# A change to a kernel

A Trainium2 kernel in raw Bass. Each change is traced through the code before it is run; then its result is given, and at the end why.

## The inputs

From the reference program:

~~~python
kernel_name = 'mk_seq_postln_d1_jaxref_r8_f908d2'
_drawn_inputs = setup_inputs
def setup_inputs(seed: int=0):
    np.random.seed(seed)
    _w = jnp.asarray
    def _L0_attn_setup():
        import jax, jax.numpy as jnp
        import numpy as np
        B, S, H, N, D = (2, 256, 128, 16, 64)
        PAD = -30000.0
        key = jax.random.key(seed)
        kx, kqkv, kout, krpe = jax.random.split(key, 4)
        x = jax.random.normal(kx, (B, S, H), jnp.float32)
        qkv = jax.random.normal(kqkv, (H, 3, N, D), jnp.float32) * H ** (-0.5)
        out_w = jax.random.normal(kout, (N, D, H), jnp.float32) * (N * D) ** (-0.5)
        rpe_bias = jax.random.normal(krpe, (N, S), jnp.float32) * 0.02
        return {'x': x, 'qkv': qkv, 'out_w': out_w, 'rpe_bias': rpe_bias}
    _L0_attn_in = _L0_attn_setup()
    def _L0_ffn_setup():
        import jax, jax.numpy as jnp
        import numpy as np
        DIM = 128
        def _reference_tuple_inner(x, W_r, W_k, W_v, mu_r, mu_k):
            B, T, C = x.shape
            x_prev = jnp.concatenate([jnp.zeros((B, 1, C), x.dtype), x[:, :-1, :]], axis=1)
            xr = mu_r * x + (1.0 - mu_r) * x_prev
            xk = mu_k * x + (1.0 - mu_k) * x_prev
            r = jax.nn.sigmoid(jnp.einsum('btc,dc->btd', xr, W_r))
            k = jnp.einsum('btc,dc->btd', xk, W_k)
            k_act = jnp.square(jax.nn.relu(k))
            out = r * jnp.einsum('btc,dc->btd', k_act, W_v)
            new_state = x[:, -1, :]
            return (out, new_state)
        key = jax.random.key(seed)
        ks = jax.random.split(key, 6)
        B, T, C = (8, 256, DIM)
        x = jax.random.normal(ks[0], (B, T, C), dtype=jnp.float32)
        s = 1.0 / np.sqrt(C)
        W_r = jax.random.uniform(ks[1], (C, C), jnp.float32, -s, s)
        W_k = jax.random.uniform(ks[2], (C, C), jnp.float32, -s, s)
        W_v = jax.random.uniform(ks[3], (C, C), jnp.float32, -s, s)
        mu_r = jax.random.uniform(ks[4], (C,), jnp.float32)
        mu_k = jax.random.uniform(ks[5], (C,), jnp.float32)
        return {'x': x, 'W_r': W_r, 'W_k': W_k, 'W_v': W_v, 'mu_r': mu_r, 'mu_k': mu_k}
    _L0_ffn_in = _L0_ffn_setup()
    _d = {'L0_attn_x': _L0_attn_in['x'], 'L0_attn_qkv': _L0_attn_in['qkv'], 'L0_attn_out_w': _L0_attn_in['out_w'], 'L0_attn_rpe_bias': _L0_attn_in['rpe_bias'], 'L0_ffn_W_r': _L0_ffn_in['W_r'], 'L0_ffn_W_k': _L0_ffn_in['W_k'], 'L0_ffn_W_v': _L0_ffn_in['W_v'], 'L0_ffn_mu_r': _L0_ffn_in['mu_r'], 'L0_ffn_mu_k': _L0_ffn_in['mu_k']}
    _x0 = _d['L0_attn_x']
    _d['L0_attn_x'] = jax.random.normal(jax.random.fold_in(jax.random.key(seed), 1), (4, 1024, 128), dtype=_x0.dtype)
    del _x0
    return _d
def setup_inputs(seed=0):
    import zlib
    import numpy as np
    out = dict(_drawn_inputs(seed))
    spreads = {}
    factors = {'L0_attn_rpe_bias': 6.542, 'L0_ffn_W_r': 3.161, 'L0_ffn_mu_r': 6.247}
    for name, (base, spread) in spreads.items():
        noise = np.random.default_rng([zlib.crc32(name.encode()), seed]).standard_normal(out[name].shape)
        drawn = base * np.exp(spread * noise) if base else spread * noise
        out[name] = jnp.asarray(drawn.astype(out[name].dtype))
    for name, factor in factors.items():
        out[name] = (out[name] * factor).astype(out[name].dtype)
    return out
~~~

## The kernel

This version passes the check below. Parts that the changes do not touch are left out, as marked.

~~~python
import concourse.bass as bass
# ... lines 2 to 8 stand in the diff
HEADS, D, SPAN = 16, 64, 256
P = 128
PAIRS = HEADS // 2
PAIR_STEPS = BATCH * PAIRS
TILES = SEQ // P
GROUP = 4
# ... lines 15 to 25 stand in the diff
def bank_list():
    out = []
    for r, (_, i) in enumerate(ROWS):
        for b0 in range(0, i + 1, 4):
            out.append((r, b0, min(4, i + 1 - b0)))
    return out
# ... lines 32 to 39 stand in the diff
    return next(k for k in range(1, NROWS)
# ... lines 41 to 72 stand in the diff
    qkv_pairs = qkv.rearrange("c m (r h) d -> r c m (h d)", h=2)
    wo_pairs = out_w.rearrange("(r h) d c -> (h d) r c", h=2)
    with ExitStack() as ctx:
        def sb(name, shape, dt=F32):
            return ctx.enter_context(nc.sbuf_tensor(name, shape, dt))
        def ps(name, shape):
            return ctx.enter_context(nc.psum_tensor(name, shape, F32))
        def sem(name):
            return ctx.enter_context(nc.semaphore(name))
        ident = sb("ident", [P, P])
        wo = sb("wo", [P, PAIRS, C])
        w_t = sb("w_t", [P, 3, C])
# ... lines 85 to 95 stand in the diff
        total = sb("total", [P, NROWS])
        inv = sb("inv", [P, NROWS])
        inv_t = [sb(f"inv_t{g}", [2 * GROUP, P]) for g in range(2)]
        inv_all = [sb(f"inv_all{g}", [P, GROUP * P]) for g in range(2)]
        pt = [[sb(f"pt{h}{g}", [P, GROUP * (g + 1), GROUP * P]) for g in range(2)] for h in range(2)]
# ... lines 101 to 105 left out
        x1 = sb("x1", [P, C])
        x1_t = sb("x1_t", [P, 1 + SEQ])
        shift = sb("shift", [P, 2, P])
        xr_t = sb("xr_t", [P, P])
        xk_t = sb("xk_t", [P, P])
        gate1, k_act, y2 = xr_t, xk_t, y1
        y3, gate = shift[:, 0, :], shift[:, 1, :]
        stats = sb("stats", [P, 2, 6])
# ... lines 114 to 128 stand in the diff
        above = pt[1][0][:, 0:2, 0:SPAN]
        w_raw = pt[1][1][:, 0, 0:3 * C].rearrange("p (a c) -> p a c", a=3)
        seq_sb = x1_t[0:HEADS, 1:1 + 4 * P]
        ps_rows = ps("ps_rows", [P, 2 * SEQ])
        ps_s = [ps_rows[:, SEQ * k:SEQ * k + SEQ] for k in range(2)]
        ps_t = [ps(f"ps_t{k}", [P, 4 * P]) for k in range(2)]
        ps_o = ps("ps_o", [P, GROUP * P])
        ps_m = ps("ps_m", [P, 4 * P])
# ... lines 137 to 140 left out
        s_xt = sem("xt_copied")
        s_wt = sem("wt_copied")
        s_rpe_t = sem("rpe_t")
# ... lines 144 to 160 stand in the diff
        s_exp = sem("exped")
        s_inv = sem("inverted")
# ... lines 163 to 175 left out
        s_x1t = sem("x1_t_ready")
        s_sig = sem("exp_gate")
        s_store = sem("stored")
        last = {k: sem(f"last_{k}") for k in (
            "x_loaded", "mix_loaded", "out_projected", "pair_projected", "part1", "y1", "stats1", "mv1", "ln1",
            "rstd1", "x1", "x1_transposed", "x1_t", "shifted", "xrk", "rk_projected", "relu_k", "k_squared", "gate", "log_gate",
            "v_projected", "y2", "y3", "stats2", "mv2", "ln2", "rstd2", "out", "stored")}
        def drive(step):
            for n in range(PAIR_STEPS):
                step(n, prev=n > 0, tile_too=n >= TILE_LAG, more=n + 1 < PAIR_STEPS)
        def proj_bank(m, c):
            if m == 0:
                return (ps_m[:, :], ps_o[:, :], ps_s[1][:, 0:512], ps_s[1][:, 512:])[c % 4]
# ... lines 189 to 198 stand in the diff
            if slot + LEAD < NROWS:
                return [(n, slot + LEAD)]
            return [(n + 1, slot + LEAD - NROWS)] if more else []
        block = ctx.enter_context(nc.Block())
        @block.sync
        def _(sp):
            sp.dma_start(rpe_in, rpe).then_inc(s_in_rpe, 16)
# ... lines 206 to 249 stand in the diff
            def store_inverse(n, g):
                sp.wait_ge(s_inv_t[g], n + 1)
# ... lines 252 to 260 left out
            def tile_loads(e):
                sp.wait_ge(s_chain, CH * e + 1)
                sp.dma_start(x_res[:, :], x_rows[e * P:e * P + P, :]).then_inc(s_xres, 16)
                for g in range(2):
                    sp.wait_ge(s_mix_d[g], 16 * PAIRS * (e // TILES + 1) + 16)
                tiles = mix_d.rearrange("(b r) d (t s) -> b t d r s", r=PAIRS, s=P)
                sp.dma_start(mix_tile[:, :, :], tiles[e // TILES, e % TILES, :, :, :]).then_inc(s_mixt, 16)
            def tile_store(e):
                sp.wait_ge(s_chain, CH * e + 2 * CH)
                sp.dma_start(out_rows[e * P:e * P + P, :], o_tile[:, :]).then_inc(s_store, 16)
            def load_mix_last(first, end):
# ... lines 272 to 278 stand in the diff
                if more:
                    load_table(n + 1)
                if n + 2 < PAIR_STEPS:
# ... lines 282 to 295 stand in the diff
                    load_mix_last(0, PAIRS - 2)
                store_inverse(n, 0)
# ... lines 298 to 315 stand in the diff
            spread_inverse(PAIR_STEPS - 1, 1)
            tile_store(PAIR_STEPS - TILE_LAG)
            for w in range(TILES // WIDE):
# ... lines 319 to 322 left out
            sp.wait_ge(last["stored"], 16 * TILES // WIDE)
            sp.wait_ge(s_store, 16 * (BATCH - 1) * TILES + 16)
        @block.gpsimd
        def _(pool):
            pool.memset(ident[:, :], 0.0).then_inc(s_const, 1)
# ... lines 328 to 334 left out
            for a in range(2):
                pool.memset(table[a][:, :, NEAR:], 0.0).then_inc(s_zero, 1)
            pool.memset(x1_t[:, 0:1], 0.0).then_inc(s_zero, 1)
            pool.memset(eps[:, :], EPS).then_inc(s_zero, 1)
            pool.memset(one[:, :], 1.0).then_inc(s_zero, 1)
            for w in range(TILES // WIDE):
                cols = columns(w)
# ... lines 342 to 345 left out
        def _(act):
# ... lines 347 to 349 left out
            act.dma_start(w_cur[1][:, :, :], qkv_pairs[1, :, :, :]).then_inc(s_w[1], 16)
            for a, m in enumerate((mu_r, mu_k)):
                act.dma_start(mu[:, a:a + 1], m.rearrange("(c a) -> c a", a=1)).then_inc(s_in_mu, 16)
# ... lines 353 to 371 stand in the diff
                        act.wait_ge(s_pv, 2 * m)
                    nc.scalar.activation(v_pair[m % 2][:, half, :],
                                         proj_bank(m, c).rearrange("p (t d) -> p t d", d=P), ACT.Copy).then_inc(s_v, 1)
            def exps(n, r):
                width = P * (ROWS[r][1] + 1)
                act.wait_ge(s_biased, NROWS * n + r + 3)
                if n > 0 and r % (2 * GROUP) == 0:
                    act.wait_ge(s_inv, 2 * n - 1 + r // (2 * GROUP))
                row = prob[:, r % PSLOTS, 0:width]
                nc.scalar.activation(row, row, ACT.Exp, bias=low[:, r:r + 1], scale=-1.0,
                                     accum_out=total[:, r:r + 1]).then_inc(s_exp, 1)
            def evacuate(n, k, tile_too):
                r, b0, nb = BANKS[k]
# ... lines 385 to 396 stand in the diff
                    nc.scalar.activation(inv_t[1][:, :], ps_t[k % 2][0:2 * GROUP, 3 * P:], ACT.Copy).then_inc(s_inv_t[1], 1)
                nc.scalar.activation(pt[h][g][:, b0:b0 + nb, P * (i % GROUP):P * (i % GROUP) + P],
                                     ps_t[k % 2][:, 0:nb * P].rearrange("p (b s) -> p b s", s=P),
                                     ACT.Copy).then_inc(s_ev[1], 1)
            def tile_step(n, slot):
                e = n - TILE_LAG
                for which, at in ((0, LN1_RSTD), (1, LN2_RSTD)):
                    if slot == at:
                        act.wait_ge(s_chain, CH * (e + 1) + (3 if which == 0 else 12))
                        nc.scalar.activation(lnv[:, which:which + 1], mv[:, which, 1:2], ACT.Ln,
                                             bias=eps[:, 0:1]).then_inc(s_ln, 1)
                        act.wait_ge(s_ln, 2 * e + which + 1)
                        nc.scalar.activation(rstd[:, which:which + 1], lnv[:, which:which + 1], ACT.Exp,
                                             scale=-0.5).then_inc(s_rstd, 1)
                if slot == RK_PROJ:
                    act.wait_ge(s_e6, e + 1)
# ... lines 413 to 419 stand in the diff
            project(0, 2)
            project(0, 3)
# ... lines 422 to 440 left out
            def ln_rstd(which, w):
                tiles = slice(WIDE * w, WIDE * (w + 1))
                act.wait_ge(last[f"mv{which + 1}"], w + 1)
                nc.scalar.activation(lnv_l[:, which, tiles], mv_l[:, which, tiles, 1], ACT.Ln, bias=eps[:, 0:1])\
                    .then_inc(last[f"ln{which + 1}"], 1)
                act.wait_ge(last[f"ln{which + 1}"], w + 1)
                nc.scalar.activation(rstd_l[:, which, tiles], lnv_l[:, which, tiles], ACT.Exp, scale=-0.5)\
                    .then_inc(last[f"rstd{which + 1}"], 1)
            def copy_x1(w):
                cols = columns(w)
                act.wait_ge(s_chain, CH * ((BATCH - 1) * TILES) + 6)
                act.wait_ge(last["x1_transposed"], w + 1)
                nc.scalar.activation(x1_t[:, 1 + cols.start:1 + cols.stop], ps_s[1][:, cols], ACT.Copy)\
                    .then_inc(last["x1_t"], 1)
            def relu_and_gate(w):
                cols = columns(w)
                act.wait_ge(last["rk_projected"], w + 1)
                nc.scalar.activation(k_l[:, cols], ps_t[w][:, :], ACT.Relu).then_inc(last["relu_k"], 1)
                nc.scalar.activation(gate_l[:, cols], ps_s[0][:, cols], ACT.Abs).then_inc(last["gate"], 1)
                act.wait_ge(last["gate"], 4 * w + 1)
                nc.scalar.activation(gate_l[:, cols], gate_l[:, cols], ACT.Exp, scale=-1.0).then_inc(last["gate"], 1)
# ... lines 462 to 465 left out
                nc.scalar.activation(gate_l[:, cols], gate_l[:, cols], ACT.Exp).then_inc(last["gate"], 1)
# ... lines 467 to 469 left out
            at = 1 + (TILES - 1) * P
            nc.scalar.activation(x1_t[:, at:at + P], ps_m[:, 0:P], ACT.Copy).then_inc(s_x1t, 1)
# ... lines 472 to 481 left out
        def _(dve):
            dve.sem_inc(s_biased, 2)
# ... lines 484 to 490 left out
            nc.vector.memset(seq_sb[:, 0:P - 1], MASKED).then_inc(s_seq, 1)
            nc.vector.memset(seq_sb[:, P - 1 + SPAN:], 0.0).then_inc(s_seq, 1)
# ... lines 493 to 509 stand in the diff
                if i % GROUP == 0:
                    dve.wait_ge(s_table[n % 2][h], 16 * (n // 2) + 16)
                before = (r - PSLOTS) % NROWS
                dve.wait_ge(s_tr, NBANKS * (n if before > r else n + 1) + sum(b[0] <= before for b in BANKS))
                dve.wait_ge(s_score, NROWS * n + r + 1)
                nc.vector.tensor_tensor_reduce(prob[:, r % PSLOTS, 0:width],
                                               ps_rows[:, score_at(r):score_at(r) + width],
                                               table[n % 2][:, h, 0:width][:, ::-1], 1.0, 3.0e38, ALU.add, ALU.min,
                                               low[:, r:r + 1]).then_inc(s_biased, 1)
            def invert(n, g):
                rows = slice(2 * GROUP * g, 2 * GROUP * (g + 1))
# ... lines 521 to 534 stand in the diff
                        dve.wait_ge(s_inv_d[0], 16 * n)
                    nc.vector.tensor_copy(inv_t[0][:, :], ps_t[k % 2][0:2 * GROUP, 3 * P:]).then_inc(s_inv_t[0], 1)
                nc.vector.tensor_copy(pt[h][g][:, b0:b0 + nb, P * (i % GROUP):P * (i % GROUP) + P],
                                      ps_t[k % 2][:, 0:nb * P].rearrange("p (b s) -> p b s", s=P)).then_inc(s_ev[0], 1)
            def store_mix(n, g):
# ... lines 540 to 542 left out
                nc.vector.tensor_tensor(mix_sb[g][:, :], ps_o[:, :], inv_all[g][:, :], ALU.mult).then_inc(s_o, 1)
            def tile_step(n, slot):
                e = n - TILE_LAG
                def link(ins, k):
                    ins.then_inc(s_chain, 1)
                    dve.wait_ge(s_chain, CH * (e + 1) + k)
                if slot == OUT_PROJ:
                    dve.wait_ge(s_e1, e + 1)
                    dve.wait_ge(s_xres, 16 * e + 16)
                    link(nc.vector.tensor_tensor(y1[:, :], ps_m[:, 0:C], x_res[:, :], ALU.add), 1)
                    link(nc.vector.bn_stats(stats[:, 0, :], y1[:, :]), 2)
                    nc.vector.bn_aggr(mv[:, 0, :], stats[:, 0, :]).then_inc(s_chain, 1)
                if slot == LN1:
                    dve.wait_ge(s_rstd, 2 * e + 1)
                    nc.vector.tensor_scalar(x1[:, :], y1[:, :], mv[:, 0, 0:1], rstd[:, 0:1],
                                            ALU.subtract, ALU.mult).then_inc(s_chain, 1)
                if slot == SHIFT:
                    dve.wait_ge(s_x1t, e + 1)
                    at = e % TILES * P
                    for a in range(2):
                        ins = nc.vector.tensor_scalar(shift[:, a, :], x1_t[:, at:at + P], mu[:, 2 + a:3 + a], None,
                                                      ALU.mult)
                    link(ins, 5)
                    for a, dst in enumerate((xr_t, xk_t)):
                        ins = nc.vector.scalar_tensor_tensor(out=dst[:, :], in0=x1_t[:, 1 + at:1 + at + P], scalar=mu[:, a:a + 1],
                                                             in1=shift[:, a, :], op0=ALU.mult, op1=ALU.add)
                    ins.then_inc(s_chain, 1)
                if slot == RK_PROJ:
                    dve.wait_ge(s_sig, e + 1)
                    nc.vector.tensor_tensor(k_act[:, :], k_act[:, :], k_act[:, :], ALU.mult)
                    nc.vector.tensor_scalar(gate1[:, :], gate, 1.0, None, ALU.add).then_inc(s_chain, 1)
                if slot == GATE:
                    dve.wait_ge(s_chain, CH * (e + 1) + 7)
                    nc.vector.reciprocal(gate, gate1[:, :]).then_inc(s_chain, 1)
                if slot == V_PROJ:
                    dve.wait_ge(s_e8, e + 1)
                    dve.wait_ge(s_chain, CH * (e + 1) + 8)
                    link(nc.vector.tensor_tensor(y2[:, :], ps_m[:, 0:C], gate, ALU.mult), 9)
                    link(nc.vector.tensor_tensor(y3, y2[:, :], x1[:, :], ALU.add), 10)
                    link(nc.vector.bn_stats(stats[:, 1, :], y3), 11)
                    nc.vector.bn_aggr(mv[:, 1, :], stats[:, 1, :]).then_inc(s_chain, 1)
                if slot == LN2:
                    dve.wait_ge(s_rstd, 2 * e + 2)
# ... lines 586 to 593 stand in the diff
            nc.vector.tensor_copy(w_t[:, :, :], ps_t[0][:, 0:3 * P].rearrange("p (a n) -> p a n", a=3)).then_inc(s_wt, 1)
            dve.wait_ge(s_in_mu, 32)
            nc.vector.tensor_scalar(mu[:, 2:4], mu[:, 0:2], -1.0, 1.0, ALU.mult, ALU.add).then_inc(s_mu, 1)
            def empty_banks(n, slot):
                for k in range(NBANKS):
                    if BANKS[k][0] == slot and EVACUATOR[k] == "0":
# ... lines 600 to 620 stand in the diff
                cols = columns(w)
# ... lines 622 to 628 stand in the diff
            def norm_stats(which, w, y):
                for t in each(w):
                    ins = nc.vector.bn_stats(stats_l[:, which, t, :], y[:, P * t:P * t + P])
                ins.then_inc(last[f"stats{which + 1}"], 1)
                dve.wait_ge(last[f"stats{which + 1}"], w + 1)
                for t in each(w):
                    ins = nc.vector.bn_aggr(mv_l[:, which, t, :], stats_l[:, which, t, :])
                ins.then_inc(last[f"mv{which + 1}"], 1)
            def normed(which, w, y, dst, done):
                dve.wait_ge(last[f"rstd{which + 1}"], w + 1)
# ... lines 639 to 642 left out
                ins.then_inc(done, 1)
            def add_last_pair(w):
                cols = columns(w)
# ... lines 646 to 651 left out
            def shift_tokens(w):
                cols = columns(w)
                dve.wait_ge(last["x1_t"], w + 1)
# ... lines 655 to 663 left out
            def log_gate(w):
                cols = columns(w)
# ... lines 666 to 669 left out
            def gated_sum(w):
                cols = columns(w)
# ... lines 672 to 703 left out
        def _(pe):
            pe.wait_ge(s_const, 2)
            pe.wait_ge(s_in_rpe, 16)
            for a in range(2):
                ins = nc.tensor.transpose(ps_t[0][:, HEADS * a:HEADS * a + HEADS],
                                          pt[0][0][0:HEADS, 0, P * a:P * a + P], ident[0:HEADS, 0:HEADS])
            ins.then_inc(s_rpe_t, 1)
            def transpose_x(b, first=0, end=TILES):
# ... lines 712 to 718 stand in the diff
                    ins = nc.tensor.transpose(ps_s[0][:, P * t:P * t + P], x_in[:, TILES * b + t, :], ident[:, :])
                ins.then_inc(s_setup_t, 1)
            transpose_x(0, 0, GROUP)
            transpose_x(0, GROUP, TILES)
            pe.wait_ge(s_rpe_t, 2)
            pe.wait_ge(s_const, 4)
            for a in range(2):
                ins = nc.tensor.matmul(ps_t[1][0:HEADS, 0:SPAN], rpe_t[:, a, :], above[:, a, :],
                                       start=(a == 0), stop=(a == 1))
# ... lines 728 to 734 stand in the diff
                if matmuls in (0, 1):
                    pe.wait_ge(s_chain, CH * (e + matmuls) + (9 if matmuls == 0 else 1))
                elif matmuls == 2:
# ... lines 738 to 740 left out
            def project(m, c, tile_too):
                if c == 0:
# ... lines 743 to 752 stand in the diff
                    wait_chunk(m, c - 4)
                if tile_too:
# ... lines 755 to 786 stand in the diff
                    _, b0, nb = BANKS[k]
                    engine = int(EVACUATOR[k - 2])
                    pe.wait_ge(s_ev[engine], EVACUATED[engine] * (n + (k >= 2)) + evacuated(engine, (k - 2) % NBANKS))
                    for b in range(nb):
                        at = P * (b0 + b)
                        ins = nc.tensor.transpose(ps_t[k % 2][:, P * b:P * b + P], prob[:, r % PSLOTS, at:at + P],
                                                  ident[:, :])
                    if k in INV_BANK:
                        g = INV_BANK.index(k)
                        pe.wait_ge(s_inv, 2 * n + g + 1)
                        ins = nc.tensor.transpose(ps_t[k % 2][0:2 * GROUP, 3 * P:],
# ... lines 798 to 804 stand in the diff
                    pe.wait_ge(s_v, 2 * n + 2)
                    for which in range(2):
                        last_bank = max(k for k in range(NBANKS) if ROWS[BANKS[k][0]][1] < GROUP * (g + 1))
                        pe.wait_ge(s_ev[which], EVACUATED[which] * (n + 1) + evacuated(which, last_bank))
                    pe.wait_ge(s_o, 2 * n + g + 1)
                final = GROUP * (g + 1) - 1
                for j in range(first, end):
                    c0 = P * max(0, j - GROUP * g)
# ... lines 813 to 817 left out
            def tile_step(n, slot, more=False):
                e = n - TILE_LAG
                if more and slot in TILE_MATMULS:
                    wait_chunk(n + 1, sum(at <= slot for at in PROJ_SLOTS) - 1)
                if slot in TILE_MATMULS:
                    wait_tile(e, TILE_MATMULS.index(slot))
                if slot == OUT_PROJ:
                    pe.wait_ge(s_mixt, 16 * e + 16)
                    for p in range(PAIRS):
                        ins = nc.tensor.matmul(ps_m[:, 0:C], mix_tile[:, p, :], wo[:, p, :],
                                               start=(p == 0), stop=(p == PAIRS - 1))
                    ins.then_inc(s_e1, 1)
                if slot == RK_PROJ:
                    pe.wait_ge(s_chain, CH * (e + 1) + 6)
                    nc.tensor.matmul(ps_m[:, 0:P], xr_t[:, :], w_t[:, 0, :], start=True, stop=True)
                    nc.tensor.matmul(ps_m[:, P:2 * P], w_t[:, 1, :], xk_t[:, :], start=True, stop=True)\
                        .then_inc(s_e6, 1)
                if slot == V_PROJ:
                    pe.wait_ge(s_chain, CH * (e + 1) + 7)
                    nc.tensor.matmul(ps_m[:, 0:C], k_act[:, :], w_t[:, 2, :], start=True, stop=True).then_inc(s_e8, 1)
# ... lines 838 to 842 left out
            project(0, 2, False)
            project(0, 3, False)
# ... lines 845 to 852 stand in the diff
            pe.wait_ge(s_in_w, 64)
            for a in range(3):
                ins = nc.tensor.transpose(ps_t[0][:, P * a:P * a + P], w_raw[:, a, :], ident[:, :])
            ins.then_inc(s_wt, 1)
# ... lines 857 to 864 stand in the diff
                        tile_step(n, slot, more)
                    if prev and slot in MIX_FAR:
                        at = GROUP * MIX_FAR.index(slot)
                        mix(n - 1, 1, at, at + GROUP)
                    if slot == MIX_NEAR:
                        mix(n, 0, 0, GROUP)
                    transpose(n, slot, tile_too)
            drive(step)
# ... lines 873 to 879 stand in the diff
                pe.wait_ge(s_o, 2 * (PAIR_STEPS - 1) + w + 2)
                for t in range(WIDE):
                    ins = nc.tensor.matmul(ps_s[1][:, P * (WIDE * w + t):P * (WIDE * w + t) + P],
                                           mix_sb[w][:, P * t:P * t + P], wo[:, PAIRS - 1, :], start=True, stop=True)
                ins.then_inc(last["pair_projected"], 1)
            def transpose_x1(w):
                pe.wait_ge(last["x1"], w + 1)
# ... lines 887 to 889 left out
            def project_rk(w):
                if w == 0:
                    for which in range(2):
                        pe.wait_ge(s_ev[which], EVACUATED[which] * (PAIR_STEPS + 1))
# ... lines 894 to 906 left out
            pe.wait_ge(last["mix_loaded"], 16 * (PAIRS - 1))
            pe.wait_ge(s_biased, NROWS * PAIR_STEPS + 2)
# ... lines 909 to 911 left out
            wait_tile((BATCH - 1) * TILES - 1, 1)
            pe.wait_ge(s_chain, CH * (BATCH - 1) * TILES + 4)
            nc.tensor.transpose(ps_m[:, 0:P], x1[:, :], ident[:, :]).then_inc(s_e4, 1)
# ... lines 915 to 917 left out
            pe.wait_ge(s_x1t, (BATCH - 1) * TILES)
# ... lines 919 to 943 left out
~~~

## The check

Each version is built for the chip and then run in the instruction-level simulator with its race detector on. The run must end, and the outputs must be finite and agree with the reference within bounds. A version can fail by a data race, a semaphore race, a deadlock, NaN or inf, wrong values, a read of memory that it has not written, or a refusal by the build. The simulator fills memory that was never written with NaN and refuses most reads of bytes that still belong to an earlier tile.

## Change 1, to the kernel above

~~~diff
--- before.py
+++ after.py
@@ -2,7 +2,6 @@
 from concourse import mybir
 from contextlib import ExitStack
 F32 = mybir.dt.float32
-F32R = mybir.dt.float32r
 ALU = mybir.AluOpType
 ACT = mybir.ActivationFunctionType
 BATCH, SEQ, C = 4, 1024, 128
@@ -15,11 +14,10 @@
 NEAR = SPAN + P
 FAR = SEQ - NEAR
 BANK = 512
-SHORTEST = 256
 MASKED = 30000.0
 EPS = 1e-5
 SCALE = -(D ** -0.5)
-ROWS = [(h, i) for g in range(TILES // GROUP) for h in range(2) for i in range(GROUP * g, GROUP * g + GROUP)]
+ROWS = [(h, i) for i in range(TILES) for h in range(2)]
 NROWS = len(ROWS)
 LEAD = 4
 PSLOTS = 8
@@ -32,8 +30,7 @@
 def score_at(r):
     if r < NROWS // 2:
         return BANK * (r % 4)
-    width = P * (ROWS[r][1] + 1)
-    return SEQ * (r % 2) + ((SEQ - width) // 2 if width - BANK < SHORTEST else 0)
+    return SEQ * (r % 2)
 def score_end(r):
     return score_at(r) + P * (ROWS[r][1] + 1 if ROWS[r][1] >= GROUP else GROUP)
 def rows_since(r):
@@ -41,32 +38,30 @@
                 if score_at((r - k) % NROWS) < score_end(r) and score_at(r) < score_end((r - k) % NROWS))
 BANKS = bank_list()
 NBANKS = len(BANKS)
-EVACUATOR = "010110010100010101110111"
+EVACUATOR = "010110010101010101010101"
 def evacuated(engine, k):
     return sum(int(c) == engine for c in EVACUATOR[:k + 1])
 EVACUATED = [evacuated(engine, NBANKS) for engine in range(2)]
-PROJ_SLOTS = (2, 3, 5, 7, 10, 14)
+PROJ_SLOTS = (3, 5, 7, 9, 13, 15)
 NPROJ = len(PROJ_SLOTS)
 OUT_PROJ, LN1_RSTD, LN1 = 0, 1, 2
 X1_T, SHIFT = 4, 4
 X1_BANK = 4
-LATE_SLOT = 8
-RK_PROJ, GATE = 9, 11
+RK_PROJ, GATE = 10, 11
 V_PROJ, LN2_RSTD, LN2 = 12, 15, 15
 TILE_MATMULS = (OUT_PROJ, RK_PROJ, V_PROJ)
 WIDE = 4
-MIX_FAR = (2, 5)
+MIX_FAR = (1, 5)
 MIX_NEAR = 11
 TILE_LAG = PAIRS + 1
 CH = 13
-INV_READY = (4, 13)
-INV_BANK = (5, 21)
+INV_READY = (4, 12)
+INV_BANK = (5, 19)
 def build(nc, x, qkv, out_w, rpe, w_r, w_k, w_v, mu_r, mu_k, out):
     seq_d = nc.dram_tensor("bias_by_distance", (HEADS, 4 * P), F32, kind="Internal").ap()
     toeplitz = bass.AP(seq_d.tensor, 0, [[4 * P, HEADS], [1, P], [1, NEAR]])
     mix_d = nc.dram_tensor("mix_transposed", (PAIR_STEPS, P, SEQ), F32, kind="Internal").ap()
     inv_d = nc.dram_tensor("inverse_sums", (2, 2, 2 * GROUP, P), F32, kind="Internal").ap()
-    xt_d = nc.dram_tensor("x_transposed", (BATCH, P, SEQ), F32, kind="Internal").ap()
     x_tiles = x.rearrange("b (t p) c -> p (b t) c", p=P)
     x_rows = x.rearrange("b s c -> (b s) c")
     out_rows = out.rearrange("b s c -> (b s) c")
@@ -85,11 +80,11 @@
         mu = sb("mu", [P, 4])
         eps = sb("eps", [P, 1])
         one = sb("one", [P, 1])
-        x_cur = sb("x_cur", [P, SEQ])
+        x_cur = sb("x_cur", [P, BATCH, SEQ])
         w_cur = [sb(f"w_cur{a}", [P, 3, P]) for a in range(2)]
-        q_hi, q_lo, k_hi, k_lo = (sb(n, [P, SEQ], F32R) for n in ("q_hi", "q_lo", "k_hi", "k_lo"))
+        q_t = [sb(f"q_t{a}", [P, SEQ]) for a in range(2)]
+        k_t = [sb(f"k_t{a}", [P, SEQ]) for a in range(2)]
         v_pair = [sb(f"v_pair{a}", [P, TILES, P]) for a in range(2)]
-        stacks = [sb(f"stacks{a}", [P, 6, SEQ], F32R) for a in range(2)]
         table = [sb(f"table{a}", [P, 2, SEQ]) for a in range(2)]
         prob = sb("prob", [P, PSLOTS, SEQ])
         low = sb("low", [P, NROWS])
@@ -114,15 +109,14 @@
         mv = sb("mv", [P, 2, 2])
         lnv = sb("lnv", [P, 2])
         rstd = sb("rstd", [P, 2])
-        mix_last = [stacks[0][:, k, :].bitcast(F32) for k in range(6)] + [table[0][:, 0, :]]
-        x_last = x_cur[:, :].rearrange("p (t c) -> p t c", c=C)
+        mix_last = sb("mix_last", [P, PAIRS - 1, SEQ])
+        x_last = x_cur[:, 0, :].rearrange("p (t c) -> p t c", c=C)
         y1_l, x1_l, shr_l, shk_l, xr_l, xk_l, gate_l, k_l = (prob[:, k, :] for k in range(8))
         y3_l, o_l = shr_l, shk_l
         stats_l = sb("stats_last", [P, 2, TILES, 6])
         mv_l = sb("mv_last", [P, 2, TILES, 2])
         lnv_l = sb("lnv_last", [P, 2, TILES])
         rstd_l = sb("rstd_last", [P, 2, TILES])
-        x_t = [pt[1][1][:, 2 * b:2 * b + 2, :].rearrange("p a s -> p (a s)") for b in range(1, BATCH)]
         x_in = prob[:, 0:BATCH, :].rearrange("p a (t c) -> p (a t) c", c=C)
         rpe_in = pt[0][0][0:HEADS, 0, 0:SPAN]
         rpe_t = pt[0][0][:, 1, 0:2 * HEADS].rearrange("p (a n) -> p a n", a=2)
@@ -144,17 +138,13 @@
         s_seq_mm = sem("seq_matmul")
         s_seq = sem("seq_ready")
         s_seq_dram = sem("seq_in_dram")
-        s_xt_dram = sem("xt_in_dram")
         s_mu = sem("mu_ready")
         s_w = [sem(f"pair_weights_loaded{a}") for a in range(2)]
-        s_x = sem("x_transposed_loaded")
+        s_x = sem("x_transposed_rest")
         s_x_first = sem("x_transposed_first_half")
         s_proj = sem("projected")
-        s_hi = sem("hi_ready")
-        s_lo = sem("lo_ready")
+        s_qk = sem("qk_ready")
         s_v = sem("v_ready")
-        s_first = sem("first_half_stacked")
-        s_stack = [sem(f"stacked{h}") for h in range(2)]
         s_table = [[sem(f"table{a}{h}") for h in range(2)] for a in range(2)]
         s_score = sem("scored")
         s_biased = sem("biased")
@@ -189,10 +179,8 @@
             return ps_m[:, :]
         def chunk_of(m, c):
             return (c % 2, c // 2) if m == 0 else (c // 2, c % 2)
-        def q_st(h, n):
-            return stacks[n % 2][:, 3 * h, :]
-        def k_st(h, n, low_part):
-            return stacks[n % 2][:, 3 * h + 1 + low_part, :]
+        def head(h):
+            return slice(D * h, D * h + D)
         def columns(w):
             return slice(WIDE * P * w, WIDE * P * (w + 1))
         def rows_ahead(n, more, slot):
@@ -206,44 +194,18 @@
             sp.dma_start(x_in[:, 0:TILES, :], x_tiles[:, 0:TILES, :]).then_inc(s_in_x[0], 16)
             sp.dma_start(w_cur[0][:, :, :], qkv_pairs[0, :, :, :]).then_inc(s_w[0], 16)
             sp.dma_start(x_in[:, TILES:, :], x_tiles[:, TILES:, :]).then_inc(s_in_x[1], 16)
-            def stack_q(n, h, done, cols=slice(0, SEQ)):
-                own, dst = slice(D * h, D * h + D), q_st(h, n)
-                sp.dma_start(dst[0:D, cols].bitcast(F32), q_hi[own, cols].bitcast(F32)).then_inc(done, 16)
-                sp.dma_start(dst[D:P, cols].bitcast(F32), q_lo[own, cols].bitcast(F32)).then_inc(done, 16)
-            def stack_k(n, h, done, cols=slice(0, SEQ)):
-                own = slice(D * h, D * h + D)
-                for dst, part in ((k_st(h, n, 0), k_hi), (k_st(h, n, 1), k_lo)):
-                    for rows in (slice(0, D), slice(D, P)):
-                        sp.dma_start(dst[rows, cols].bitcast(F32), part[own, cols].bitcast(F32)).then_inc(done, 16)
             def load_table(n):
                 for h in range(2):
                     sp.dma_start(table[n % 2][:, h, 0:NEAR], toeplitz[n % PAIRS * 2 + h, :, :])\
                         .then_inc(s_table[n % 2][h], 16)
-            first, second = slice(0, SEQ // 2), slice(SEQ // 2, SEQ)
             sp.wait_ge(s_seq, 3)
             sp.dma_start(seq_d, seq_sb).then_inc(s_seq_dram, 16)
-            sp.wait_ge(s_lo, 2)
-            stack_q(0, 0, s_first, first)
-            stack_k(0, 0, s_first, first)
             sp.wait_ge(s_seq_dram, 16)
             sp.wait_ge(s_zero, 2)
             load_table(0)
-            sp.wait_ge(s_lo, 4)
-            stack_q(0, 1, s_stack[1])
-            stack_k(0, 1, s_stack[1])
-            stack_q(0, 0, s_stack[0], second)
-            stack_k(0, 0, s_stack[0], second)
-            sp.wait_ge(s_xt, BATCH - 1)
-            for b in range(1, BATCH):
-                sp.dma_start(xt_d[b, :, :], x_t[b - 1]).then_inc(s_xt_dram, 16)
             def load_weights(m):
                 sp.wait_ge(s_proj, NPROJ * (m - 1))
                 sp.dma_start(w_cur[m % 2][:, :, :], qkv_pairs[m % PAIRS, :, :, :]).then_inc(s_w[m % 2], 16)
-            def load_x_transposed(b):
-                sp.wait_ge(s_proj, NPROJ * PAIRS * b)
-                if b == 1:
-                    sp.wait_ge(s_xt_dram, 16 * (BATCH - 1))
-                sp.dma_start(x_cur[:, :], xt_d[b, :, :]).then_inc(s_x, 16)
             def store_mix(n, g):
                 sp.wait_ge(s_o, 2 * n + g + 2)
                 sp.dma_start(mix_d[n, :, GROUP * P * g:GROUP * P * (g + 1)], mix_sb[g][:, :]).then_inc(s_mix_d[g], 16)
@@ -272,7 +234,7 @@
                 for g in range(2):
                     sp.wait_ge(s_mix_d[g], 16 * (PAIR_STEPS - PAIRS + end) + 16)
                 for k in range(first, end):
-                    sp.dma_start(mix_last[k], mix_d[PAIR_STEPS - PAIRS + k, :, :]).then_inc(last["mix_loaded"], 16)
+                    sp.dma_start(mix_last[:, k, :], mix_d[PAIR_STEPS - PAIRS + k, :, :]).then_inc(last["mix_loaded"], 16)
             def step(n, prev, tile_too, more):
                 if more and n > 0:
                     sp.wait_ge(s_biased, NROWS * n + 2)
@@ -282,14 +244,7 @@
                     load_weights(n + 2)
                 if prev:
                     spread_inverse(n - 1, 1)
-                if more:
-                    sp.wait_ge(s_lo, 4 * n + 6)
-                    if n > 0:
-                        sp.wait_ge(s_score, NROWS * n)
-                    for h in range(2):
-                        stack_q(n + 1, h, s_stack[h])
-                else:
-                    sp.wait_ge(s_x, 16 * BATCH)
+                if not more:
                     sp.wait_ge(s_proj, NPROJ * PAIR_STEPS)
                     sp.dma_start(x_last, x_tiles[:, TILES * (BATCH - 1):, :]).then_inc(last["x_loaded"], 16)
                     sp.wait_ge(s_biased, NROWS * n + 2)
@@ -298,18 +253,12 @@
                 if prev:
                     store_mix(n - 1, 1)
                 spread_inverse(n, 0)
-                if more:
-                    sp.wait_ge(s_lo, 4 * n + 8)
-                    for h in range(2):
-                        stack_k(n + 1, h, s_stack[h])
                 if n + 1 >= TILE_LAG:
                     tile_loads(n + 1 - TILE_LAG)
                 if not more:
                     load_mix_last(PAIRS - 2, PAIRS - 1)
                 store_mix(n, 0) if more else None
                 store_inverse(n, 1)
-                if (n + 2) % PAIRS == 0 and n + 2 < PAIR_STEPS:
-                    load_x_transposed((n + 2) // PAIRS)
                 if tile_too:
                     tile_store(n - TILE_LAG)
             drive(step)
@@ -353,19 +302,14 @@
             act.dma_start(wo[:, :, :], wo_pairs).then_inc(s_in_w, 16)
             def copy_x(b):
                 act.wait_ge(s_setup_t, b + 2)
-                nc.scalar.activation(x_t[b - 1], ps_s[0], ACT.Copy).then_inc(s_xt, 1)
+                nc.scalar.activation(x_cur[:, b, :], ps_s[0], ACT.Copy).then_inc(s_xt, 1)
             def project(m, c):
-                if c == 0 and m > 0:
-                    if m == 1:
-                        act.wait_ge(s_first, 96)
-                    for h in range(2):
-                        act.wait_ge(s_stack[h], 96 * m)
                 act.wait_ge(s_proj, NPROJ * m + c + 1)
                 if c < 4:
                     which, at = chunk_of(m, c)
-                    dst, scale = ((q_hi, SCALE), (k_hi, 1.0))[which]
+                    dst, scale = ((q_t, SCALE), (k_t, 1.0))[which]
                     half = slice(512 * at, 512 * at + 512)
-                    nc.scalar.activation(dst[:, half], proj_bank(m, c), ACT.Copy, scale=scale).then_inc(s_hi, 1)
+                    nc.scalar.activation(dst[m % 2][:, half], proj_bank(m, c), ACT.Copy, scale=scale).then_inc(s_qk, 1)
                 else:
                     half = slice(4 * (c - 4), 4 * (c - 4) + 4)
                     if c == 4 and m >= 2:
@@ -385,12 +329,10 @@
                 h, i = ROWS[r]
                 g = i // GROUP
                 act.wait_ge(s_pv, 2 * n + g + 1)
-                if n == 0 and r == 3 * GROUP:
-                    act.wait_ge(s_xt_dram, 16 * (BATCH - 1))
                 act.wait_ge(s_tr, NBANKS * (n + 1) + k + 1)
                 if k == X1_BANK and tile_too:
                     at = 1 + (n - TILE_LAG) % TILES * P
-                    nc.scalar.activation(x1_t[:, at:at + P], ps_t[k % 2][:, P:2 * P], ACT.Copy).then_inc(s_x1t, 1)
+                    nc.scalar.activation(x1_t[:, at:at + P], ps_t[k % 2][:, 3 * P:], ACT.Copy).then_inc(s_x1t, 1)
                 if k == INV_BANK[1]:
                     if n > 0:
                         act.wait_ge(s_inv_d[1], 16 * n)
@@ -413,7 +355,7 @@
                     nc.scalar.activation(gate, ps_m[:, 0:P], ACT.Exp, scale=-1.0)
                     nc.scalar.activation(k_act[:, :], ps_m[:, P:2 * P], ACT.Relu).then_inc(s_sig, 1)
             act.wait_ge(s_setup_t, 2)
-            nc.scalar.activation(x_cur[:, SEQ // 2:], ps_s[0][:, SEQ // 2:], ACT.Copy).then_inc(s_x, 16)
+            nc.scalar.activation(x_cur[:, 0, SEQ // 2:], ps_s[0][:, SEQ // 2:], ACT.Copy).then_inc(s_x, 1)
             project(0, 0)
             project(0, 1)
             copy_x(1)
@@ -493,17 +435,9 @@
             dve.wait_ge(s_rpe_t, 1)
             nc.vector.tensor_copy(rpe_t, ps_t[0][:, 0:2 * HEADS].rearrange("p (a n) -> p a n", a=2)).then_inc(s_rpe_t, 1)
             dve.wait_ge(s_setup_t, 1)
-            nc.vector.tensor_copy(x_cur[:, 0:SEQ // 2], ps_s[0][:, 0:SEQ // 2]).then_inc(s_x_first, 1)
+            nc.vector.tensor_copy(x_cur[:, 0, 0:SEQ // 2], ps_s[0][:, 0:SEQ // 2]).then_inc(s_x_first, 1)
             dve.wait_ge(s_seq_mm, 1)
             nc.vector.tensor_copy(seq_sb[:, P - 1:P - 1 + SPAN], ps_t[1][0:HEADS, 0:SPAN]).then_inc(s_seq, 1)
-            def project(m, c):
-                dve.wait_ge(s_hi, 4 * m + c + 1)
-                which, at = chunk_of(m, c)
-                hi, lo, scale = ((q_hi, q_lo, SCALE), (k_hi, k_lo, 1.0))[which]
-                half = slice(512 * at, 512 * at + 512)
-                nc.vector.scalar_tensor_tensor(out=lo[:, half], in0=proj_bank(m, c), scalar=scale,
-                                               in1=hi[:, half].bitcast(F32), op0=ALU.mult, op1=ALU.subtract)\
-                    .then_inc(s_lo, 1)
             def bias(n, r):
                 h, i = ROWS[r]
                 width = P * (i + 1)
@@ -521,14 +455,13 @@
                 dve.wait_ge(s_exp, NROWS * n + 2 * GROUP * (g + 1))
                 if n > 0:
                     dve.wait_ge(s_tr, NBANKS * n + INV_BANK[g] + 1)
-                nc.vector.reciprocal(inv[:, rows], total[:, rows]).then_inc(s_inv, 1)
+                nc.vector.reciprocal(inv[:, rows].rearrange("p (h i) -> p i h", h=2),
+                                     total[:, rows].rearrange("p (i h) -> p i h", h=2)).then_inc(s_inv, 1)
             def evacuate(n, k):
                 r, b0, nb = BANKS[k]
                 h, i = ROWS[r]
                 g = i // GROUP
                 dve.wait_ge(s_pv, 2 * n + g + 1)
-                if n == 0 and r == 3 * GROUP:
-                    dve.wait_ge(s_xt_dram, 16 * (BATCH - 1))
                 dve.wait_ge(s_tr, NBANKS * (n + 1) + k + 1)
                 if k == INV_BANK[0]:
                     if n > 0:
@@ -586,8 +519,6 @@
                     dve.wait_ge(s_store, 16 * e + 16)
                     nc.vector.tensor_scalar(o_tile[:, :], y3, mv[:, 1, 0:1], rstd[:, 1:2],
                                             ALU.subtract, ALU.mult).then_inc(s_chain, 1)
-            for c in range(4):
-                project(0, c)
             for r in range(LEAD):
                 bias(0, r)
             dve.wait_ge(s_wt, 1)
@@ -600,21 +531,18 @@
                         evacuate(n, k)
             def step(n, prev, tile_too, more):
                 for slot in range(NROWS):
-                    if slot == LATE_SLOT:
-                        empty_banks(n, slot)
                     for row in rows_ahead(n, more, slot):
                         bias(*row)
+                    if tile_too and slot == GATE:
+                        tile_step(n, slot)
                     if slot in INV_READY:
                         invert(n, INV_READY.index(slot))
-                    if more and slot in PROJ_SLOTS[:4]:
-                        project(n + 1, PROJ_SLOTS.index(slot))
-                    if slot != LATE_SLOT:
-                        empty_banks(n, slot)
+                    empty_banks(n, slot)
                     if prev and slot == MIX_FAR[1] + 1:
                         store_mix(n - 1, 1)
                     if slot == MIX_NEAR + 1:
                         store_mix(n, 0)
-                    if tile_too:
+                    if tile_too and slot != GATE:
                         tile_step(n, slot)
             drive(step)
             def add_residual(w):
@@ -622,7 +550,7 @@
                 dve.wait_ge(s_tr, NBANKS * (PAIR_STEPS + 1))
                 dve.wait_ge(last["x_loaded"], 16)
                 dve.wait_ge(last["out_projected"], w + 1)
-                nc.vector.tensor_tensor(y1_l[:, cols], ps_s[0][:, cols], x_cur[:, cols], ALU.add)\
+                nc.vector.tensor_tensor(y1_l[:, cols], ps_s[0][:, cols], x_cur[:, 0, cols], ALU.add)\
                     .then_inc(last["part1"], 1)
             def each(w):
                 return range(WIDE * w, WIDE * (w + 1))
@@ -712,7 +640,7 @@
                 pe.wait_ge(s_in_x[min(b, 1)], 16)
                 if b == 1:
                     pe.wait_ge(s_x_first, 1)
-                    pe.wait_ge(s_x, 16)
+                    pe.wait_ge(s_x, 1)
                 if b > 1:
                     pe.wait_ge(s_xt, b - 1)
                 for t in range(first, end):
@@ -728,7 +656,7 @@
             ins.then_inc(s_seq_mm, 1)
             def wait_chunk(m, c):
                 if 0 <= c < 4:
-                    pe.wait_ge(s_lo, 4 * m + c + 1)
+                    pe.wait_ge(s_qk, 4 * m + c + 1)
                 else:
                     pe.wait_ge(s_v, 2 * m + (c - 3 if c > 0 else 0))
             def wait_tile(e, matmuls):
@@ -743,10 +671,10 @@
                     pe.wait_ge(s_w[m % 2], 16 * (m // 2) + 16)
                     if m == 0:
                         pe.wait_ge(s_x_first, 1)
-                    else:
-                        pe.wait_ge(s_x, 16 * (m // PAIRS) + 16)
+                    elif m % PAIRS == 0:
+                        pe.wait_ge(s_xt, m // PAIRS)
                 if m == 0 and c == 2:
-                    pe.wait_ge(s_x, 16)
+                    pe.wait_ge(s_x, 1)
                 if m > 0:
                     wait_chunk(m, c - 1)
                 elif c >= 4:
@@ -755,32 +683,30 @@
                     wait_tile(m - 1 - TILE_LAG, sum(at < PROJ_SLOTS[c] for at in TILE_MATMULS))
                 if c < 4:
                     which, at = chunk_of(m, c)
-                    ins = nc.tensor.matmul(proj_bank(m, c), w_cur[m % 2][:, which, :], x_cur[:, 512 * at:512 * at + 512],
+                    ins = nc.tensor.matmul(proj_bank(m, c), w_cur[m % 2][:, which, :], x_cur[:, m // PAIRS, 512 * at:512 * at + 512],
                                            start=True, stop=True)
                 else:
                     for t in range(4):
                         at = P * (4 * (c - 4) + t)
-                        ins = nc.tensor.matmul(proj_bank(m, c)[:, P * t:P * t + P], x_cur[:, at:at + P], w_cur[m % 2][:, 2, :],
+                        ins = nc.tensor.matmul(proj_bank(m, c)[:, P * t:P * t + P], x_cur[:, m // PAIRS, at:at + P], w_cur[m % 2][:, 2, :],
                                                start=True, stop=True)
                 ins.then_inc(s_proj, 1)
             def score(n, r):
-                h, i = ROWS[r]
-                if n == 0 and r == 0:
-                    pe.wait_ge(s_first, 96)
-                elif i % GROUP == 0:
-                    pe.wait_ge(s_stack[h], 96 * n + 96)
-                pe.wait_ge(s_biased, NROWS * n + r + 3 - rows_since(r))
-                at, width = score_at(r), P * (i + 1)
-                cut = BANK - at % BANK
-                for c0, c1 in ((0, min(cut, width)), (cut, width)):
-                    if c0 >= c1:
-                        continue
-                    c1 = max(c1, c0 + SHORTEST)
-                    for low_part in range(2):
-                        ins = nc.tensor.matmul(ps_rows[:, at + c0:at + c1], q_st(h, n)[:, P * i:P * i + P],
-                                               k_st(h, n, low_part)[:, c0:c1], start=(low_part == 0),
-                                               stop=(low_part == 1))
-                ins.then_inc(s_score, 1)
+                i = ROWS[r][1]
+                if n == 0 and i < GROUP:
+                    pe.wait_ge(s_qk, 2)
+                else:
+                    pe.wait_ge(s_qk, 4 * n + 4)
+                pe.wait_ge(s_biased, NROWS * n + max(r + h + 3 - rows_since(r + h) for h in range(2)))
+                width = P * (i + 1)
+                for c0 in range(0, width, BANK):
+                    c1 = min(c0 + BANK, width)
+                    for h in range(2):
+                        at = score_at(r + h)
+                        ins = nc.tensor.matmul(ps_rows[:, at + c0:at + c1], q_t[n % 2][head(h), P * i:P * i + P],
+                                               k_t[n % 2][head(h), c0:c1], start=True, stop=True)
+                        if c1 == width:
+                            ins.then_inc(s_score, 1)
             def transpose(n, r, tile_too):
                 pe.wait_ge(s_exp, NROWS * n + r + 1)
                 for k in (k for k in range(NBANKS) if BANKS[k][0] == r):
@@ -798,7 +724,7 @@
                                                   inv[:, 2 * GROUP * g:2 * GROUP * (g + 1)], ident[:, :])
                     if k == X1_BANK and tile_too:
                         pe.wait_ge(s_chain, CH * (n - TILE_LAG + 1) + 4)
-                        ins = nc.tensor.transpose(ps_t[k % 2][:, P:2 * P], x1[:, :], ident[:, :])
+                        ins = nc.tensor.transpose(ps_t[k % 2][:, 3 * P:], x1[:, :], ident[:, :])
                     ins.then_inc(s_tr, 1)
             def mix(n, g, first, end):
                 if first == 0:
@@ -845,8 +771,8 @@
             transpose_x(2)
             transpose_x(3)
             pe.wait_ge(s_xt, BATCH - 1)
-            pe.wait_ge(s_lo, 4)
-            for r in range(LEAD):
+            pe.wait_ge(s_qk, 4)
+            for r in range(0, LEAD, 2):
                 score(0, r)
             project(0, 4, False)
             project(0, 5, False)
@@ -857,8 +783,9 @@
             pe.wait_ge(s_wt, 2)
             def step(n, prev, tile_too, more):
                 for slot in range(NROWS):
-                    for row in rows_ahead(n, more, slot):
-                        score(*row)
+                    if slot % 2 == 0:
+                        for row in rows_ahead(n, more, slot):
+                            score(*row)
                     if more and slot in PROJ_SLOTS:
                         project(n + 1, PROJ_SLOTS.index(slot), tile_too)
                     if tile_too:
@@ -873,7 +800,7 @@
             def out_project(w):
                 for t in range(WIDE * w, WIDE * (w + 1)):
                     for p in range(PAIRS - 1):
-                        ins = nc.tensor.matmul(ps_s[0][:, P * t:P * t + P], mix_last[p][:, P * t:P * t + P],
+                        ins = nc.tensor.matmul(ps_s[0][:, P * t:P * t + P], mix_last[:, p, P * t:P * t + P],
                                                wo[:, p, :], start=(p == 0), stop=(p == PAIRS - 2))
                 ins.then_inc(last["out_projected"], 1)
             def project_last_pair(w):
~~~

### Trace

1. Hunks in order.
- `F32R`, `SHORTEST` go. `ROWS` becomes tile-major, r = 2i+h. `score_at` puts long rows at `SEQ * (r % 2)`.
- `EVACUATOR`, `PROJ_SLOTS`, `RK_PROJ`, `MIX_FAR`, `INV_READY`, `INV_BANK` are retuned; `xt_d` goes.
- SBUF: `x_cur` [P,4,SEQ], `q_t`/`k_t` double buffers, own `mix_last`; stacks and hi/lo go.
- Semaphores `s_hi`, `s_lo`, `s_first`, `s_stack`, `s_xt_dram` go; `s_qk` comes; `s_x` counts 1.
- sync: stack copies and x reloads go. ACT: `copy_x` targets `x_cur`; `project` loses its stack waits; x1 copy reads `3 * P:`.
- DVE: `project` goes, `invert` permutes, GATE moves ahead of the inversion and evacuation, `LATE_SLOT` goes.
- PE: `score` handles two heads at a time from 64-partition halves.

2. Space. Removed: four hi/lo at 4 KiB, 48 KiB of stacks, 4 KiB `x_cur` = 68 KiB. Added: 16 + 16 + 28 = 60 KiB. The total shrinks.

3. Score banks. `ps_rows` is four 2 KiB banks. Rows 0..7 take bank r%4; rows 8..15 take banks 0-1 (h=0) or 2-3 (h=1). Each `c0` chunk of 512 starts on a bank boundary, so no matmul crosses one. The Trainium skill's PSUM page warns that different row tiles must not write one bank at once. The two heads contract over partitions 0-63 and 64-127, so they are different row tiles; rows r and r+1 sit in different banks for r<8 (0/1 or 2/3) and for r≥8 (0-1 / 2-3). No collision inside a pair.

4. Are a pair's banks free? `s_biased` starts at 2, so waiting for r+3-k means row r-k is biased.
- Rows 4,5: k=4 for each; max(3,4)=4, rows 0,1 read.
- Rows 8,9: row 8 spans 0..640 and meets row 5 (k=3); row 9 spans 1024..1664 and meets row 7 (k=2). max(8,10)=10, so rows 0..7 are read.
- Rows 10,11: k=2; wait 12, rows 0..9 read.
- Next n, rows 0,1: k=2 and 3, value 1: rows through 14 read, which covers banks 0 and 1. Rows 2,3: k=3 and 4, value 2: row 15 read.
- First trip: rows 0..3 need at most 2, which `dve.sem_inc(s_biased, 2)` gives.

5. Can pairing deadlock? PE slot 4 scores 8,9 and needs bias 7, at the front of DVE slot 3, whose score was issued at PE slot 2. PE slot 6 needs bias 9, DVE slot 5, scored at PE slot 4. Slot 12 issues next rows 0,1, needing row 14 from DVE slot 10; slot 14 needs row 15 from DVE slot 11. Slot 0 needs rows 0,1 of this n, DVE slots 12 and 13 of the previous step. Each comes strictly earlier. `s_score` is incremented h=0 then h=1 only on the final chunk (`c1 == width`), and the tensor page says matmuls complete in program order, so `s_score >= NROWS*n + r + 1` means row r.

6. Is `q_t[m % 2]` overwritten while read? ACT writes chunk c of m=n+1 after `s_proj >= NPROJ*m+c+1`. PE issues that projection at slot 3 of step n, after all scores of n-1 (last issued at slot 10 of n-1). Completion order on PE closes it. Readers: `s_qk >= 4n+4`; chunks 0..3 run at slots 3,5,7,9, before the first use at slot 12. At n=0 PE has already waited for 4.

7. `ps_m` sharing. Chunk c+1 waits for chunk c through `wait_chunk`, and ACT is now the only reader. RK at slot 10 counts four chunks, so waits c=3: `s_qk` 4(n+1)+4. V at 12 waits the same. Chunk 4 at 13 counts three tile matmuls, the branch chunk 5 formerly used (partly in left-out lines 738-740). It depends on y2 in DVE slot 12. That slot first does bias (n+1,0), scored at PE slot 12; then `invert(n,1)`, which needs exp of row 15, biased at DVE slot 11; then evacuates row 12, transposed at PE slot 12; then does `store_mix(n, 0)`, which needs `mix(n,0)` of PE slot 11 and sync's `spread_inverse(n, 0)`. None of these needs PE slot 13. The ACT loop, lines 422-440, is left out, so its own placement is not visible.

8. Setup. `x_cur[:,0]` halves come from DVE (`s_x_first`) and ACT (`s_x` by 1; both printed waits are for 1). `copy_x(b)` writes `x_cur[:, b, :]`; PE waits `s_xt` 3 before scoring, so batches 1..3 at m=8,16,24 are written. Rows then may overwrite `ps_s[0]`, since copies are done, and `ps_s[1]`, since `s_qk >= 4` means ACT read chunks 2 and 3. `x_in` shares `prob`, but bias 0 follows `s_score`, after the PE transposes. `pt[1][1]` now holds only `w_raw`, transposed before the steps.

9. Transpose banks. Rows 0..7 give k=0..7, rows 8..15 two each: 24. The new `EVACUATOR` has 24 characters. Index 5 is '0' (DVE copies `inv_t[0]`), index 19 is '1' (ACT copies `inv_t[1]`), index 4 is '1' (ACT copies x1). Does column 3P lie free? k=5 is row 5, i=2, nb=3; k=19 is row 13, i=6, b0=4, nb=3; k=4 is row 4, nb=3. All use 0..384 only. The old x1 place P:2P would have overlapped; the new one does not.

10. Inversion. Groups are columns 8g..8g+7 in (i h) order; the output view writes (h i), which is the order of rows in `inv_t` that the later spread keeps using. Elementwise shapes agree, [P,4,2] on both sides. PE reads `inv` at slots 5 and 13, after DVE slots 4 and 12. `total` reuse is held by the ACT `s_inv` wait: r=0 of n+1 needs 2n+1, group 0 of n; r=8 of n needs 2n, group 1 of n-1.

11. Mix. `mix(n-1,1)` at slots 1 and 5 waits for bank 23, transposed at slot 15 of n-1, and for the store of `mix(n-1,0)` at DVE slot 12. `mix(n,0)` at 11 follows the store at DVE slot 6. Group-1 evacuations start at row 8, after slot 5. `v_pair` is overwritten only after `s_pv >= 2m`.

12. Tile links. GATE at 11 waits link 7, issued by DVE itself at slot 10; moving it ahead of the evacuation adds no foreign wait. SHIFT at 4 waits ACT's x1 copy of bank 4, transposed at PE slot 4, which needs only bias 7 and link 4.

13. Tail and sync. The removed DMA waits guarded stacks that no longer exist. `x_last` overwrites `x_cur[:,0]` after all projections. `mix_last` has its seven planes, each loaded before `mix_loaded` reaches 16*(PAIRS-1).

14. Weighing. Every printed dependency closes. Values should improve slightly, plain fp32 replacing the split product. The riskiest new access is the pair of half-array score matmuls into `ps_rows`, closed by the `max(r + h + 3 - rows_since(r + h) ...)` wait and the disjoint banks. What remains is the unseen ACT loop and start-up increments. The forecast is a pass.

Verdict before the run: it passes the check (chance of passing: 84 in 100).

### Result

The version failed with a data race.

~~~text
PsumBankConflict: PSUM bank conflict (core 0): Activation READ(ps_m) and the earlier PE WRITE(ps_m) both use PSUM bank 7, partitions 0-31, and nothing orders them: the earlier instruction is PE instruction #4463 and engine Activation is only synchronized with PE instructions through #4449.
Prior Instruction I-15315 :  PE Matmult out=[dt.float32@ps_m_set:[[512, 128], [1, 128]]] in=[dt.float32@wo_set+384:[[1024, 128], [1, 128]], dt.float32@mix_tile_set+384:[[1024, 128], [1, 128]]] start_tensor_calc=False stop_tensor_calc=False tile_size=(128, 128) tile_position=(0, 0) 
Current Instruction I-3852 : ACT Activation wait:S[projected]>=192 out=[dt.float32@v_pair1_set+512:[[1024, 128], [1, 512]]] in=[dt.float32@ps_m_set:[[512, 128], [1, 512]], 0, 1, 0] func=ActivationFunctionType.Copy  update:S[v_ready]++1
~~~

## Trying a fix

The message sets an ACT read of `ps_m`, waiting `projected` >= 192 and writing the second half of `v_pair1`, against an unordered PE write from `wo` and `mix_tile`. NPROJ*m + c + 1 = 192 gives m=31, c=5, projected in step 30. The write is OUT_PROJ's p=3 matmul (offset 384) in step 31, slot 0. In earlier steps `wait_chunk(n + 1, -1)` waits `s_v >= 2(n+1)` there; at n=31 `more` is false, so that wait is absent. Chunk 5 formerly ran at slot 14, where slot 15's wait for ACT's evacuation of bank 21 likely covered the copy. `PROJ_SLOTS` ending in 15 removed that cover. The repair must order all 64 V copies before OUT_PROJ of step 31. Waiting inside `tile_step` keeps the new slots and stays satisfiable in any left-out tail call.

~~~diff
--- before.py
+++ after.py
@@ -746,4 +746,6 @@
                 if more and slot in TILE_MATMULS:
                     wait_chunk(n + 1, sum(at <= slot for at in PROJ_SLOTS) - 1)
+                elif slot == OUT_PROJ:
+                    pe.wait_ge(s_v, 2 * PAIR_STEPS)
                 if slot in TILE_MATMULS:
                     wait_tile(e, TILE_MATMULS.index(slot))
~~~

`s_v` rises twice per pair step, so 64 marks the end of ACT's chunk 5 copy for m=31, the very read in the message. Later matmuls of step 31 follow in PE order. The new wait has the form already used at slot 0 of every earlier tile step, so a deadlock is unlikely, and the count is reachable. No memory is added. What weighs against is a second fault hidden behind this one in the retuned schedule or tail. Chance of passing: 84 in 100.

The patched version passed the check.

The run confirms the cause: with `s_v` ordered before OUT_PROJ of step 31 the version passes; the patched version was not run on a chip. This is a cure. The wait gives up only the overlap that was the fault; the slots of the change stay. What covered the copy at slot 14 rests on a left-out ACT loop, a guess marked likely. The printed lines show no second place to mend.

## Why change 1 failed

The rule that decides is bank ownership: two engines on one PSUM bank and quadrant need an order between them, as the Trainium skill's PSUM page states. PE's slot 15 waits reach back only to evacuations of slot 14, so they could protect a copy no later than that slot's. On a chip (not run) an overlap raises `PSUM_COLLISION` and gives wrong reads, and an early OUT_PROJ overwrites unread V values: harm, if the timing meets it.

The trace in hindsight. Step 7 went wrong. It traced `ps_m` through chunk 4 and the RK and V matmuls, but not on to OUT_PROJ after chunk 5, though it had noted that ACT reads `ps_m`. It used `wait_chunk` as if always present. Walking the last trip shows the gap: the printed waits of `tile_step` before OUT_PROJ there, `wait_tile` and `s_mixt`, do not ask for `s_v`. Step 12 also passed over OUT_PROJ, and step 14's "Every printed dependency closes" was therefore wrong. Step 14's riskiest access, the paired scores, is not where the failure lay. Two smaller slips did not cause the fault: step 12's "needs only bias 7 and link 4" leaves out slot 4's `s_exp` and `s_ev` waits, and step 13's "guarded stacks" leaves out the removed waits for the x copies (`s_xt_dram`, `s_x`). The counts in steps 2, 4 and 9 hold on recount, and the patched version passes with all of them unchanged.

To carry over. When a retuned slot moves the last use of a shared PSUM bank to the end of a step, trace the next step's first write to that bank on the final trip, where guards such as `more` drop the wait.
